# Ordering the layer-1 weight reloads on the SP queue after the Activation queue's scratch stores in a two-layer Strassen-style FFN kernel

A Trainium2 kernel in raw Bass, reviewed for correctness before it was run.

## The reference

~~~python
import numpy as np
import jax
import jax.numpy as jnp
def _softmax(x, axis=-1):
    return jax.nn.softmax(x, axis=axis)
def _gelu(x):
    return jax.nn.gelu(x, approximate=True)
def _silu(x):
    return jax.nn.silu(x)
def _sigmoid(x):
    return jax.nn.sigmoid(x)
def _layernorm(x, axis=-1, eps=1e-05):
    m = jnp.mean(x, axis=axis, keepdims=True)
    v = jnp.var(x, axis=axis, keepdims=True)
    return (x - m) / jnp.sqrt(v + eps)
def _scatter_add(tgt, idx, src, axis=0):
    return tgt.at[idx].add(src)
def _segment_sum(src, seg, n):
    return jax.ops.segment_sum(src, seg, n)
kernel_name = 'mk_adaln_ffn_d2_seqx_r4_91ae7b'
def setup_inputs(seed: int=0):
    np.random.seed(seed)
    _w = jnp.asarray
    def _rec_inputs():
        import jax
        import jax.numpy as jnp
        _rk = jax.random.key(seed)
        x = -0.000125 + 0.9999 * jax.random.normal(jax.random.fold_in(_rk, 1), (32, 64, 1024), jnp.float32)
        _lenS = 64 - jax.random.randint(jax.random.fold_in(_rk, 7), (32,), 0, max(1, 64 // 4) + 1, jnp.int32)
        _lenS2 = 64 - jax.random.randint(jax.random.fold_in(_rk, 8), (32,), 0, max(1, 64 // 4) + 1, jnp.int32)
        cond_128 = 0.0061147 + 1.02565 * jax.random.normal(jax.random.fold_in(_rk, 11), (32, 128), jnp.float32)
        fside_S_0 = -0.022604 + 0.987366 * jax.random.normal(jax.random.fold_in(_rk, 12), (64,), jnp.float32)
        return (x, cond_128, fside_S_0)
    x, cond_128, fside_S_0 = _rec_inputs()
    def _L0_cond_setup():
        import jax, jax.numpy as jnp
        import numpy as np
        from jax import lax
        N, C_IN, L = (32, 64, 1024)
        C_OUT, K, GROUPS = (64, 9, 4)
        C_DIM, PAD, STRIDE = (128, 4, 1)
        key = jax.random.key(seed)
        k1, k2, k3, k4, k5 = jax.random.split(key, 5)
        x = jax.random.normal(k1, (N, C_IN, L), dtype=jnp.float32)
        c = jax.random.normal(k2, (N, C_DIM), dtype=jnp.float32)
        weight = jax.random.normal(k3, (C_OUT, C_IN // GROUPS, K), dtype=jnp.float32)
        c_weight = jax.random.normal(k4, (C_OUT, C_DIM), dtype=jnp.float32)
        bias = jax.random.normal(k5, (C_OUT,), dtype=jnp.float32)
        return {'x': x, 'c': c, 'weight': weight, 'c_weight': c_weight, 'bias': bias}
    _L0_cond_all = _L0_cond_setup()
    _L0_cond_in = {k: v for k, v in _L0_cond_all.items() if k in ('weight', 'c_weight')}
    del _L0_cond_all
    def _L0_ffn_setup():
        import jax, jax.numpy as jnp
        import numpy as np
        RANKS = (8, 16, 32, 64)
        TOPK = 1
        SCALING = 1.0 / 4
        key = jax.random.key(seed)
        ks = jax.random.split(key, 7)
        D_IN, D_OUT, MAX_R, N_RANKS = (1024, 1024, 64, len(RANKS))
        B_, S_ = (4, 512)
        return {'hidden_states': jax.random.normal(ks[0], (B_, S_, D_IN), jnp.float32), 'W': jax.random.normal(ks[1], (D_OUT, D_IN), jnp.float32) * 0.02, 'b': jax.random.normal(ks[2], (D_OUT,), jnp.float32) * 0.02, 'A': jax.random.normal(ks[3], (MAX_R, D_IN), jnp.float32) * 0.02, 'B': jnp.zeros((D_OUT, MAX_R), jnp.float32) + jax.random.normal(ks[4], (D_OUT, MAX_R), jnp.float32) * 0.02, 'gate_w': jax.random.normal(ks[5], (N_RANKS, D_IN), jnp.float32) * 0.02, 'gate_b': jax.random.normal(ks[6], (N_RANKS,), jnp.float32) * 0.02}
    _L0_ffn_all = _L0_ffn_setup()
    _L0_ffn_in = {k: v for k, v in _L0_ffn_all.items() if k in ('W', 'b', 'A', 'B', 'gate_w', 'gate_b')}
    del _L0_ffn_all
    def _L1_cond_setup():
        import jax, jax.numpy as jnp
        import numpy as np
        K = 8
        T = 1.0
        D_EMBD = 128
        IN_C = 64
        OUT_C = 64
        BS = 32
        H = 1024
        HID = 128
        key = jax.random.key(seed)
        ks = jax.random.split(key, 10)
        s = lambda fan_in: 1.0 / np.sqrt(fan_in)
        return {'x': jax.random.normal(ks[0], (BS, IN_C, H), dtype=jnp.float32), 'embedding': jax.random.normal(ks[1], (BS, D_EMBD), dtype=jnp.float32), 'W0': jax.random.normal(ks[2], (D_EMBD, HID), dtype=jnp.float32) * s(D_EMBD), 'b0': jnp.zeros((HID,), dtype=jnp.float32), 'W1': jax.random.normal(ks[3], (HID, HID), dtype=jnp.float32) * s(HID), 'b1': jnp.zeros((HID,), dtype=jnp.float32), 'W2': jax.random.normal(ks[4], (HID, K), dtype=jnp.float32) * s(HID), 'b2': jnp.zeros((K,), dtype=jnp.float32), 'weight': jax.random.normal(ks[5], (K, OUT_C, IN_C, 1), dtype=jnp.float32) * s(IN_C), 'bias_k': jax.random.normal(ks[6], (K, OUT_C), dtype=jnp.float32) * 0.1}
    _L1_cond_all = _L1_cond_setup()
    _L1_cond_in = {k: v for k, v in _L1_cond_all.items() if k in ('W0', 'b0', 'W1', 'b1', 'W2', 'b2', 'weight', 'bias_k')}
    del _L1_cond_all
    def _L1_ffn_setup():
        import jax, jax.numpy as jnp
        import numpy as np
        def sparsemax(z):
            E = z.shape[-1]
            z_sorted = -jnp.sort(-z, axis=-1)
            z_cum = jnp.cumsum(z_sorted, axis=-1)
            k = jnp.arange(1, E + 1, dtype=z.dtype)
            support = 1.0 + k * z_sorted > z_cum
            k_z = jnp.sum(support, axis=-1, keepdims=True)
            tau_sum = jnp.take_along_axis(z_cum, k_z.astype(jnp.int32) - 1, axis=-1)
            tau = (tau_sum - 1.0) / k_z.astype(z.dtype)
            return jnp.maximum(z - tau, 0.0)
        key = jax.random.key(seed)
        ks = jax.random.split(key, 6)
        B, S, D_IN, D_OUT, E, R = (8, 512, 1024, 1024, 8, 16)
        x = jax.random.normal(ks[0], (B, S, D_IN), dtype=jnp.float32)
        W_base = jax.random.normal(ks[1], (D_OUT, D_IN), dtype=jnp.float32) * D_IN ** (-0.5)
        b_base = jax.random.normal(ks[2], (D_OUT,), dtype=jnp.float32) * 0.01
        W_router = jax.random.normal(ks[3], (E, D_IN), dtype=jnp.float32) * D_IN ** (-0.5)
        b_router = jnp.zeros((E,), dtype=jnp.float32)
        lora_A = jax.random.normal(ks[4], (E, D_IN, R), dtype=jnp.float32) * D_IN ** (-0.5)
        lora_B = jnp.zeros((E, R, D_OUT), dtype=jnp.float32)
        return {'x': x, 'W_base': W_base, 'b_base': b_base, 'W_router': W_router, 'b_router': b_router, 'lora_A': lora_A, 'lora_B': lora_B}
    _L1_ffn_all = _L1_ffn_setup()
    _L1_ffn_in = {k: v for k, v in _L1_ffn_all.items() if k in ('W_base', 'b_base', 'W_router', 'b_router', 'lora_A', 'lora_B')}
    del _L1_ffn_all
    return {'x': x, 'cond_128': cond_128, 'fside_S_0': fside_S_0, 'L0_cond_weight': _L0_cond_in['weight'], 'L0_cond_c_weight': _L0_cond_in['c_weight'], 'L0_ffn_W': _L0_ffn_in['W'], 'L0_ffn_b': _L0_ffn_in['b'], 'L0_ffn_A': _L0_ffn_in['A'], 'L0_ffn_B': _L0_ffn_in['B'], 'L0_ffn_gate_w': _L0_ffn_in['gate_w'], 'L0_ffn_gate_b': _L0_ffn_in['gate_b'], 'L1_cond_W0': _L1_cond_in['W0'], 'L1_cond_b0': _L1_cond_in['b0'], 'L1_cond_W1': _L1_cond_in['W1'], 'L1_cond_b1': _L1_cond_in['b1'], 'L1_cond_W2': _L1_cond_in['W2'], 'L1_cond_b2': _L1_cond_in['b2'], 'L1_cond_weight': _L1_cond_in['weight'], 'L1_cond_bias_k': _L1_cond_in['bias_k'], 'L1_ffn_W_base': _L1_ffn_in['W_base'], 'L1_ffn_b_base': _L1_ffn_in['b_base'], 'L1_ffn_W_router': _L1_ffn_in['W_router'], 'L1_ffn_b_router': _L1_ffn_in['b_router'], 'L1_ffn_lora_A': _L1_ffn_in['lora_A'], 'L1_ffn_lora_B': _L1_ffn_in['lora_B']}
def reference(x, cond_128, fside_S_0, L0_cond_weight, L0_cond_c_weight, L0_ffn_W, L0_ffn_b, L0_ffn_A, L0_ffn_B, L0_ffn_gate_w, L0_ffn_gate_b, L1_cond_W0, L1_cond_b0, L1_cond_W1, L1_cond_b1, L1_cond_W2, L1_cond_b2, L1_cond_weight, L1_cond_bias_k, L1_ffn_W_base, L1_ffn_b_base, L1_ffn_W_router, L1_ffn_b_router, L1_ffn_lora_A, L1_ffn_lora_B):
    import jax
    import jax.numpy as jnp
    def _L0_cond_ref(x, c, weight, c_weight, bias):
        import jax, jax.numpy as jnp
        import numpy as np
        from jax import lax
        N, C_IN, L = (32, 64, 1024)
        C_OUT, K, GROUPS = (64, 9, 4)
        C_DIM, PAD, STRIDE = (128, 4, 1)
        out = lax.conv_general_dilated(x, weight, window_strides=(STRIDE,), padding=[(PAD, PAD)], dimension_numbers=('NCH', 'OIH', 'NCH'), feature_group_count=GROUPS)
        ctx = jnp.einsum('nd,od->no', c, c_weight)
        out = out + ctx[:, :, None] + bias[None, :, None]
        return out
    def _L0_ffn_ref(hidden_states, W, b, A, B, gate_w, gate_b):
        import jax, jax.numpy as jnp
        import numpy as np
        RANKS = (8, 16, 32, 64)
        TOPK = 1
        SCALING = 1.0 / 4
        bsz, seq, d_in = hidden_states.shape
        out = jnp.einsum('bsd,od->bso', hidden_states, W) + b
        x = hidden_states.reshape(-1, d_in)
        scores = x @ gate_w.T + gate_b
        probs = jax.nn.softmax(scores, axis=-1)
        routing_weights, selected = jax.lax.top_k(probs, TOPK)
        routing_weights = routing_weights / jnp.sum(routing_weights, axis=-1, keepdims=True)
        lora_outputs = jnp.stack([x @ A[:r, :].T @ B[:, :r].T for r in RANKS], axis=1)
        sel = jnp.take_along_axis(lora_outputs, selected[:, :, None], axis=1)
        final = jnp.sum(sel * routing_weights[:, :, None], axis=1)
        return out + final.reshape(bsz, seq, -1)
    def _L1_cond_ref(x, embedding, W0, b0, W1, b1, W2, b2, weight, bias_k):
        import jax, jax.numpy as jnp
        import numpy as np
        K = 8
        T = 1.0
        D_EMBD = 128
        IN_C = 64
        OUT_C = 64
        BS = 32
        H = 1024
        HID = 128
        h = jax.nn.gelu(embedding @ W0 + b0, approximate=False)
        h = jax.nn.gelu(h @ W1 + b1, approximate=False)
        att = jax.nn.softmax((h @ W2 + b2) / T, axis=-1)
        agg_w = jnp.einsum('bk,koi->boi', att, weight[..., 0])
        agg_b = att @ bias_k
        out = jnp.einsum('boi,bih->boh', agg_w, x) + agg_b[:, :, None]
        return out
    def _L1_ffn_ref(x, W_base, b_base, W_router, b_router, lora_A, lora_B):
        import jax, jax.numpy as jnp
        import numpy as np
        def sparsemax(z):
            E = z.shape[-1]
            z_sorted = -jnp.sort(-z, axis=-1)
            z_cum = jnp.cumsum(z_sorted, axis=-1)
            k = jnp.arange(1, E + 1, dtype=z.dtype)
            support = 1.0 + k * z_sorted > z_cum
            k_z = jnp.sum(support, axis=-1, keepdims=True)
            tau_sum = jnp.take_along_axis(z_cum, k_z.astype(jnp.int32) - 1, axis=-1)
            tau = (tau_sum - 1.0) / k_z.astype(z.dtype)
            return jnp.maximum(z - tau, 0.0)
        base_out = jnp.einsum('bsd,od->bso', x, W_base) + b_base
        logits = jnp.einsum('bsd,ed->bse', x, W_router) + b_router
        weights = sparsemax(logits)
        h = jnp.einsum('bsd,edr->bser', x, lora_A)
        expert_out = jnp.einsum('bser,bse,ero->bso', h, weights, lora_B)
        return base_out + expert_out
    x = x + _L0_ffn_ref(_L0_cond_ref(x, cond_128, L0_cond_weight, L0_cond_c_weight, fside_S_0), L0_ffn_W, L0_ffn_b, L0_ffn_A, L0_ffn_B, L0_ffn_gate_w, L0_ffn_gate_b)
    x = x + _L1_ffn_ref(_L1_cond_ref(x, cond_128, L1_cond_W0, L1_cond_b0, L1_cond_W1, L1_cond_b1, L1_cond_W2, L1_cond_b2, L1_cond_weight, L1_cond_bias_k), L1_ffn_W_base, L1_ffn_b_base, L1_ffn_W_router, L1_ffn_b_router, L1_ffn_lora_A, L1_ffn_lora_B)
    return x
_drawn_inputs = setup_inputs
def setup_inputs(seed=0):
    import zlib
    import numpy as np
    out = dict(_drawn_inputs(seed))
    spreads = {'L1_cond_b0': (0.0, 0.473),
     'L1_cond_b1': (0.0, 0.334),
     'L1_cond_b2': (0.0, 0.276),
     'L1_ffn_b_router': (0.0, 0.8),
     'L1_ffn_lora_B': (0.0, 0.1)}
    factors = {'L0_ffn_b': 28.623, 'L0_ffn_gate_b': 40.536, 'L1_cond_bias_k': 8.0, 'L1_ffn_b_base': 64.0}
    for name, (base, spread) in spreads.items():
        noise = np.random.default_rng([zlib.crc32(name.encode()), seed]).standard_normal(out[name].shape)
        drawn = base * np.exp(spread * noise) if base else spread * noise
        out[name] = jnp.asarray(drawn.astype(out[name].dtype))
    for name, factor in factors.items():
        out[name] = (out[name] * factor).astype(out[name].dtype)
    return out
~~~

## The kernel before

This version failed with a data race:

~~~text
RaceCondition: Single-core race (core 0)
READ(lb_scratch) without proper synchronization with prior op WRITE(lb_scratch) that updates prep_stored0 to 272, but this READ only waited on prep_stored0 >= 256. Both are SDMA packets (numbered per (queue, engine) ring, over the whole run, in the order their producers registered them): prior is packets on HWDGE queue of Activation (qActDynamicHW) engines 0,1,2,3,4,5,6,7,8,9,10,11,12,13,14,15 (#76 on engine 0); current is packets on HWDGE queue of SP (qSPDynamicHW) engines 0,1,2,3,4,5,6,7,8,9,10,11,12,13,14,15 (#129 on engine 0): different DMA queues, and nothing but a waited semaphore orders [cut]
Prior Instruction I-1447 : ACT DMACopy wait:S[prep_lo]>=33 out=[dt.float32@lb_scratch_set:[[1024, 128], [1, 464]]] in=[dt.float32@stg_hi_set:[[1856, 128], [1, 464]]] queue=qActDynamicHW mode=Copy oob_is_err=True cce_op=AluOpType.bypass single_packet=False ant_dge_precooked=True  update:S[prep_stored0]+=16
Current Instruction I-293 :  SP DMACopy wait:S[c22_done]>=8 out=[dt.float32@lb_hi_set:[[1024, 128], [1, 1024]]] in=[dt.float32@lb_scratch_set:[[1024, 128], [1, 1024]]] queue=qSPDynamicHW mode=Copy oob_is_err=True cce_op=AluOpType.bypass single_packet=False ant_dge_precooked=True  update:S[lb_loaded]+=16
~~~

Parts that the change does not touch are left out, as marked.

~~~python
from contextlib import ExitStack
import numpy as np
import concourse.bass as bass
from concourse import mybir
F32 = mybir.dt.float32
F32R = mybir.dt.float32r
ALU = mybir.AluOpType
ACT = mybir.ActivationFunctionType
AX_X = mybir.AxisListType.X
P = 128
NB, CH, D = 32, 64, 1024
TILES = NB * CH // P
PAIRS = TILES // 2
NCH = D // P
HK = NCH // 2
BANK = 512
GROUPS, TAPS, PAD = 4, 9, 4
GC = CH // GROUPS
POS = P // GC
QB = D // POS
QX = QB + 1
TOEP = 2 * POS + POS - 1
RANK = 64
RANKS = (8, 16, 32, 64)
HID0 = RANK + len(RANKS)
BIAS_HI, BIAS_LO = 64, 96
ROWS0 = BIAS_LO + 1
EXP, ER = 8, 16
HID1 = EXP * ER + EXP
W0COLS, W1COLS = D + HID0, D + HID1
HALF = (432, 464)
PLAIN = (W0COLS - 2 * HALF[0], W1COLS - 2 * HALF[1])
REST = (D - 2 * HALF[0], D - 2 * HALF[1])
HMAX, PMAX = max(HALF), max(PLAIN)
# ... lines 35 to 38 left out
SLOTS = 7
P1, P2, P3, P4, P5, P6, P7 = range(7)
KMIX = 8
OQ = P // (2 * KMIX)
MIXES = CH // OQ
EMB = 128
WARM, WARM_WEIGHTS = 7, 6
PK_C = 0
PK_CW = PK_C + NB
# ... lines 48 to 51 left out
PACK = PK_B0 + 2
RW_FS = 0
RW_GB = RW_FS + CH
RW_B2 = RW_GB + len(RANKS)
RW_RB = RW_B2 + KMIX
ROW = RW_RB + EXP
PREP_JOBS = ((), ((0, B11), (2, B21)), ((3, B22), (0, T1)), ((1, T3), (3, T2)), ((2, T4),))
PREP_BASE = 5 * HK
PREP_STEPS = PREP_BASE + 7
PREP_FIRST, PREP_LAST = 1, 6
PREP_A_PAIR = 5
STAGES = 4
def prep_jobs_before(step):
    done = min(step, PREP_BASE)
    n = done // 5 * 7 + (0, 0, 2, 4, 6)[done % 5]
# ... lines 67 to 69 left out
def build(nc, x, xblk, toep, wcat0, bcat0, bias0, wcat1, bcat1, b_base, pack, rows, mixw, bias_k, out):
    x_t = x.rearrange("(t n) c h -> t (n c) h", n=2)
    out_t = out.rearrange("(t n) c h -> t (n c) h", n=2)
    def scratch(name, shape):
        return nc.dram_tensor(name, shape, F32, kind="Internal").ap()
# ... lines 75 to 81 left out
    with ExitStack() as ctx:
        def sb(name, shape, dt=F32):
            return ctx.enter_context(nc.sbuf_tensor(name, shape, dt))
        def bank(name):
            return ctx.enter_context(nc.psum_tensor(name, [P, BANK], F32))
        def sem(name):
            return ctx.enter_context(nc.semaphore(name))
# ... lines 89 to 130 left out
        with nc.sbuf_tensor("w_raw", [P, NCH, W0COLS], F32) as w_raw:
            pass
        s_hi = sb("s_hi", [P, 4, HK, P], F32R)
        s_lo = sb("s_lo", [P, 4, HK, P], F32R)
        praw = sb("praw", [P, TILES * P])
        stg_hi = sb("stg_hi", [P, STAGES, HMAX], F32R)
        stg_lo = sb("stg_lo", [P, STAGES, HMAX], F32R)
        b_x, b_y, b_z, b_w = bank("b_x"), bank("b_y"), bank("b_z"), bank("b_w")
        b_p = [bank("b_p0"), bank("b_p1")]
        b_m, b_u = bank("b_m"), bank("b_u")
        s_pk, s_rw, s_bk, s_mixw = sem("s_pk"), sem("s_rw"), sem("s_bk"), sem("s_mixw")
        s_filt = [sem(f"s_filt{g}") for g in range(GROUPS)]
        s_lb, s_bias0, s_bbase = sem("s_lb"), sem("s_bias0"), sem("s_bbase")
        w_loaded = [sem(f"w_loaded{k}") for k in range(NCH)]
        ctx_loaded, agg_loaded = sem("ctx_loaded"), sem("agg_loaded")
        blk_loaded = [sem("blk_loaded0"), sem("blk_loaded1")]
        x_loaded = [sem(f"x_loaded{q}") for q in range(4)]
        x_stored = [sem(f"x_stored{q}") for q in range(4)]
        slot_loaded = [sem(f"slot_loaded{i}") for i in range(SLOTS)]
        wp_loaded, lb_loaded = sem("wp_loaded"), sem("lb_loaded")
        ctx_stored, aggb_stored, agg_stored = sem("ctx_stored"), sem("aggb_stored"), sem("agg_stored")
        prep_raw = sem("prep_raw")
        prep_stored = [sem(f"prep_stored{i}") for i in range(STAGES)]
        whi_done, wlo_done = sem("whi_done"), sem("wlo_done")
        t_sum = sem("t_sum")
        thi_done = [sem(f"thi_done{i}") for i in range(SLOTS)]
        tlo_done = [sem(f"tlo_done{i}") for i in range(SLOTS)]
        lbhi_done, lblo_done, bias_split = sem("lbhi_done"), sem("lblo_done"), sem("bias_split")
        ahi_done = [sem(f"ahi_done{i}") for i in range(4)]
        alo_done = [sem(f"alo_done{i}") for i in range(4)]
        s_sum = sem("s_sum")
        shi_done = [sem(f"shi_done{i}") for i in range(4)]
        slo_done = [sem(f"slo_done{i}") for i in range(4)]
        uthi_done, uthi_second, utlo_done = sem("uthi_done"), sem("uthi_second"), sem("utlo_done")
        prep_hi, prep_lo, prep_sum = sem("prep_hi"), sem("prep_lo"), sem("prep_sum")
        mix_done, sum_done = sem("mix_done"), sem("sum_done")
        dense0_done = sem("dense0_done")
        pl_done = sem("pl_done")
        p_done = [sem(f"p{i + 1}_done") for i in range(7)]
        c11_done, c12_done, c21_done, c22_done = sem("c11_done"), sem("c12_done"), sem("c21_done"), sem("c22_done")
        q_done = [sem("q0_done"), sem("q1_done")]
        took_p1, took_p5, took_u2, took_w = sem("took_p1"), sem("took_p5"), sem("took_u2"), sem("took_w")
        fin11, fin12, fin21, fin22 = sem("fin11"), sem("fin12"), sem("fin21"), sem("fin22")
        finq = [sem("finq0"), sem("finq1")]
        x_biased = [sem(f"x_biased{q}") for q in range(4)]
        gate_op, gate_max, exp_done = sem("gate_op"), sem("gate_max"), sem("exp_done")
        gated, ut_done = sem("gated"), sem("ut_done")
        consts = sem("consts")
        ctx_mm, ctx_sum = sem("ctx_mm"), sem("ctx_sum")
        mlp_mm, mlp_h = sem("mlp_mm"), sem("mlp_h")
        att_op, att_exp, att_t, att_copied = sem("att_op"), sem("att_exp"), sem("att_t"), sem("att_copied")
        att_diag_done = sem("att_diag_done")
        agg_mm, agg_zero, agg_read = sem("agg_mm"), sem("agg_zero"), sem("agg_read")
        aggb_mm, aggb_copied = sem("aggb_mm"), sem("aggb_copied")
        block = ctx.enter_context(nc.Block())
        LAST = 2 * PAIRS - 1
        GATE0, GATE1 = 7, 6
        N_CONSTS = 9 + EXP
        CONVS = 2 * TILES
        def hi(part):
            return part.bitcast(F32)
        def region(q, l):
            return q // 2, *((0, HALF[l]) if q % 2 == 0 else (HALF[l], D))
        def slot_b(part, i, l):
            return part[:, i, :, 0:HALF[l]]
        def raw_block(kc, i):
            h = HALF[0]
            return w_raw[:, kc + HK * (i // 2), h * (i % 2):h * (i % 2) + h]
        def prep_block(i):
            return praw[:, HMAX * i:HMAX * i + HMAX]
        def prep_job(step, n):
            if step < PREP_BASE:
                kc = step // 5
                i, slot = PREP_JOBS[step % 5][n]
                return HMAX * i, HMAX, wb_d[:, slot, :, kc, :]
            if step < PREP_BASE + 3:
                at = HMAX * (2 * (step - PREP_BASE - 1) + n)
                return at, HMAX, wp_d[:, :, at:at + HMAX]
            at = HMAX * (2 * (step - PREP_BASE - 4) + n)
            width = min(HMAX, D - at)
            return at, width, lb_d[:, :, at:at + width]
        def prep_sums_needed(step):
            done = min(step, PREP_BASE)
            return done // 5 * 4 + (0, 0, 1, 3, 4)[done % 5]
        def prep_loads(step):
            done = min(step // 5 + 1, HK) * 32
            return done + 16 * (step >= PREP_BASE) + 16 * (step >= PREP_BASE + 3)
        def a_free(eng, op, g):
            if g == 1:
                eng.wait_ge(dense0_done, 1 + op // 2)
            elif g > 1:
                if op == A11:
                    eng.wait_ge(p_done[P1], g - 1)
                if op == A12:
                    eng.wait_ge(p_done[P2], g - 1)
                if op == A21:
                    eng.wait_ge(pl_done, 2 * g)
                if op == A22:
                    eng.wait_ge(p_done[P4], g - 1)
        S_ORDER = (S1, S3, S2, S4)
        @block.sync
        def _(sp):
            def load_blocks(T):
                if T < TILES:
                    sp.dma_start(blk[T % 2][:, :], xblk[T]).then_inc(blk_loaded[T % 2], 16)
                elif T < 2 * TILES:
                    sp.dma_start(blk[T % 2][:, 0:D], x1_t[T - TILES]).then_inc(blk_loaded[T % 2], 16)
            def load_rows(g):
                if g <= LAST:
                    l = layer(g)
                    src = (ctx_d, aggb_d)[l].rearrange("(g n) c -> g (n c)", n=4)[g - PAIRS * l]
                    sp.dma_start(ctx_row[:, :, :].rearrange("p t c -> p (t c)"),
                                 src.partition_broadcast(P)).then_inc(ctx_loaded, 16)
            def load_agg(g):
                if PAIRS <= g <= LAST:
                    t = 2 * (g - PAIRS)
                    sp.dma_start(agg[:, :, :], agg_d[t:t + 2].rearrange("t p c -> p t c")).then_inc(agg_loaded, 16)
            def load_w(k):
                sp.dma_start(w_raw[:, k, :], wcat0[:, k, :]).then_inc(w_loaded[k], 16)
            def load_x(q, g):
                l = layer(g)
                s, a, b = region(q, l)
                sp.dma_start(xs[s][:, a:b], (x_t, x1_t)[l][2 * (g - PAIRS * l) + s][:, a:b]).then_inc(x_loaded[q], 16)
            def store_x(q, g):
                l = layer(g)
                s, a, b = region(q, l)
                sp.dma_start((x1_t, out_t)[l][2 * (g - PAIRS * l) + s][:, a:b], xs[s][:, a:b]).then_inc(x_stored[q], 16)
            def stored(q, g):
                sp.wait_ge(x_stored[q], 16 * (g + 1))
            sp.dma_start(pk[:, :], pack).then_inc(s_pk, 16)
            load_blocks(0)
            for g in range(GROUPS):
                src = bass.AP(toep.tensor, g * GC * TOEP * GC, [[TOEP * GC, GC], [GC, POS], [1, 2 * P]])
                sp.dma_start(filt[:, g, :], src).then_inc(s_filt[g], 16)
            for k in range(4):
                load_w(k)
            sp.wait_ge(ctx_sum, 1)
            sp.dma_start(ctx_d, ctx_sb[:, :]).then_inc(ctx_stored, 16)
            load_blocks(1)
            for k in range(4, NCH):
                load_w(k)
            sp.dma_start(bias_raw[BIAS_HI:ROWS0, :], bias0).then_inc(s_bias0, 16)
            sp.dma_start(xs[1][:, :], bcat0).then_inc(s_lb, 16)
            load_x(0, 0)
            load_x(1, 0)
            sp.wait_ge(mix_done, 2)
            load_blocks(2)
            sp.wait_ge(ctx_stored, 16)
            sp.wait_ge(sum_done, 4)
            load_rows(1)
            load_blocks(3)
            sp.wait_ge(bias_split, 1)
            sp.dma_start(mixw_sb[:, :, :], mixw).then_inc(s_mixw, 16)
            sp.wait_ge(lblo_done, 1)
            load_x(2, 0)
            load_x(3, 0)
            sp.wait_ge(aggb_copied, 1)
            sp.dma_start(aggb_d, aggb_sb[:, :]).then_inc(aggb_stored, 16)
            sp.wait_ge(fin11, 1)
            store_x(0, 0)
            sp.wait_ge(fin12, 1)
            sp.wait_ge(finq[0], 1)
            store_x(1, 0)
            sp.wait_ge(mix_done, 6)
            load_blocks(4)
            stored(0, 0)
            load_x(0, 1)
            stored(1, 0)
            load_x(1, 1)
            sp.wait_ge(fin21, 1)
            store_x(2, 0)
            sp.wait_ge(fin22, 1)
            sp.wait_ge(finq[1], 1)
            store_x(3, 0)
            sp.wait_ge(agg_read, 4)
            sp.dma_start(agg_d.rearrange("t p c -> p t c"),
                         praw[:, :].rearrange("p (t c) -> p t c", c=P)).then_inc(agg_stored, 16)
            sp.wait_ge(mix_done, 8)
            load_blocks(5)
            sp.wait_ge(sum_done, 8)
            load_rows(2)
            stored(2, 0)
            load_x(2, 1)
            stored(3, 0)
            load_x(3, 1)
            sp.wait_ge(aggb_stored, 16)
            for g in range(1, LAST + 1):
                if g > 1:
                    sp.wait_ge(fin22, g)
                    sp.wait_ge(finq[1], g)
                    store_x(3, g - 1)
                    sp.wait_ge(fin12, g)
                    store_x(1, g - 1)
                    stored(3, g - 1)
                    stored(1, g - 1)
                    if g == PAIRS:
                        for q in (0, 1, 3, 2):
                            load_x(q, g)
                    else:
                        load_x(3, g)
                        load_x(1, g)
                if g == PAIRS - 1:
                    sp.wait_ge(pl_done, 2 * PAIRS)
                    for part, half in ((wp_hi, 0), (wp_lo, 1)):
                        sp.dma_start(hi(part[:, :, :].rearrange("p k c -> p (k c)")), wp_d[half]).then_inc(wp_loaded, 16)
                    for i, product in ((B11, P1), (B21, P2)):
                        sp.wait_ge(p_done[product], g)
                        for part, half in ((wb_hi, 0), (wb_lo, 1)):
                            sp.dma_start(hi(part[:, i, :, :]), wb_d[half, i]).then_inc(slot_loaded[i], 16)
                if g < LAST:
                    sp.wait_ge(mix_done, 2 * (2 * g + 2) + 2)
                    load_blocks(2 * g + 4)
                if g == PAIRS - 1:
                    for i, product in ((T4, P4), (T1, P5)):
                        sp.wait_ge(p_done[product], g)
                        for part, half in ((wb_hi, 0), (wb_lo, 1)):
                            sp.dma_start(hi(part[:, i, :, :]), wb_d[half, i]).then_inc(slot_loaded[i], 16)
                sp.wait_ge(fin11, g + 1)
                store_x(0, g)
                stored(0, g)
                if g < LAST and g + 1 != PAIRS:
                    load_x(0, g + 1)
                if g < LAST:
                    sp.wait_ge(mix_done, 2 * (2 * g + 3) + 2)
                    load_blocks(2 * g + 5)
                    if g == PAIRS - 2:
                        sp.wait_ge(agg_stored, 16)
                    load_agg(g + 2)
                    sp.wait_ge(sum_done, 2 * (2 * g + 3) + 2)
                    load_rows(g + 2)
                if g == PAIRS - 1:
                    sp.dma_start(bbase, b_base.partition_broadcast(P)).then_inc(s_bbase, 16)
                    sp.wait_ge(p_done[P6], g)
                    for part, half in ((wb_hi, 0), (wb_lo, 1)):
                        sp.dma_start(hi(part[:, T2, :, :]), wb_d[half, T2]).then_inc(slot_loaded[T2], 16)
                sp.wait_ge(fin21, g + 1)
                store_x(2, g)
                stored(2, g)
                if g < LAST and g + 1 != PAIRS:
                    load_x(2, g + 1)
                if g == PAIRS - 1:
                    for i, product in ((T3, P7), (B22, P3)):
                        sp.wait_ge(p_done[product], g)
                        for part, half in ((wb_hi, 0), (wb_lo, 1)):
                            sp.dma_start(hi(part[:, i, :, :]), wb_d[half, i]).then_inc(slot_loaded[i], 16)
                    sp.wait_ge(c12_done, g + 1)
                    sp.wait_ge(c22_done, g + 1)
                    for part, half in ((lb_hi, 0), (lb_lo, 1)):
                        sp.dma_start(hi(part[:, :]), lb_d[half]).then_inc(lb_loaded, 16)
            sp.wait_ge(fin22, LAST + 1)
            sp.wait_ge(finq[1], LAST + 1)
            store_x(3, LAST)
            sp.wait_ge(fin12, LAST + 1)
            sp.wait_ge(finq[0], LAST + 1)
            store_x(1, LAST)
            for q in range(4):
                stored(q, LAST)
        @block.gpsimd
        def _(pool):
            pool.memset(ones[:, :], 1.0).then_inc(consts, 1)
            pool.memset(ident[:, :], 0.0).then_inc(consts, 1)
            pool.wait_ge(consts, 2)
            pool.affine_select(out=ident[:, :], in_=ident[:, :], compare_op=ALU.not_equal, fill=1.0, base=0,
                               pattern=[[-1, P]], channel_multiplier=1).then_inc(consts, 1)
            pool.affine_select(out=diag[:, :], in_=ones[:, 0:2 * OQ], compare_op=ALU.is_ge, fill=0.0, base=0,
                               pattern=[[-KMIX, 2 * OQ]], channel_multiplier=1).then_inc(consts, 1)
            pool.wait_ge(consts, 4)
            pool.affine_select(out=diag[:, :], in_=diag[:, :], compare_op=ALU.is_ge, fill=0.0, base=KMIX - 1,
                               pattern=[[KMIX, 2 * OQ]], channel_multiplier=-1).then_inc(consts, 1)
            for k in range(EXP):
                pool.memset(inv_k[:, k:k + 1], 1.0 / (k + 1)).then_inc(consts, 1)
            pool.memset(keep[:, 0:1], 1.0).then_inc(consts, 1)
            pool.wait_ge(consts, N_CONSTS - 3)
            pool.memset(hi(ut_lo[RANK:P, :, :]), 0.0).then_inc(consts, 1)
            pool.wait_ge(consts, N_CONSTS - 2)
            pool.memset(hi(ut_lo[BIAS_HI:BIAS_HI + 1, :, :]), 1.0).then_inc(consts, 1)
            pool.wait_ge(consts, N_CONSTS - 1)
            pool.memset(hi(ut_lo[BIAS_LO:BIAS_LO + 1, :, :]), 1.0).then_inc(consts, 1)
            pool.wait_ge(consts, N_CONSTS)
            pool.wait_ge(lbhi_done, 1)
            pool.tensor_tensor(lb_lo[BIAS_LO:ROWS0, :], bias_raw[BIAS_LO:ROWS0, :], hi(lb_lo[BIAS_LO:ROWS0, :]),
                               ALU.subtract).then_inc(bias_split, 1)
            pool.wait_ge(bias_split, 1)
            for kc in range(HK):
                pool.wait_ge(wlo_done, 2 * (kc + HK) + 1)
                pool.tensor_tensor(raw_block(kc, 0), raw_block(kc, 1), raw_block(kc, 0), ALU.subtract).then_inc(t_sum, 1)
                pool.tensor_tensor(raw_block(kc, 1), raw_block(kc, 3), raw_block(kc, 1), ALU.subtract).then_inc(t_sum, 1)
                pool.wait_ge(t_sum, 4 * kc + 2)
                pool.tensor_tensor(raw_block(kc, 3), raw_block(kc, 3), raw_block(kc, 0), ALU.subtract).then_inc(t_sum, 1)
                pool.wait_ge(t_sum, 4 * kc + 3)
                pool.tensor_tensor(raw_block(kc, 2), raw_block(kc, 2), raw_block(kc, 3), ALU.subtract).then_inc(t_sum, 1)
            for i in (T1, T2, T3, T4):
                pool.wait_ge(tlo_done[i], HK)
            pool.memset(praw[:, :], 0.0).then_inc(agg_zero, 1)
            def sums(g):
                n = 4 * (g - 1)
                pool.wait_ge(alo_done[A21], g + 1)
                pool.wait_ge(alo_done[A22], g + 1)
                pool.tensor_tensor(mixed[:, A22, :, :], mixed[:, A21, :, :], mixed[:, A22, :, :], ALU.add).then_inc(s_sum, 1)
                pool.wait_ge(alo_done[A11], g + 1)
                pool.wait_ge(s_sum, n + 1)
                pool.tensor_tensor(mixed[:, A21, :, :], mixed[:, A11, :, :], mixed[:, A21, :, :], ALU.subtract).then_inc(s_sum, 1)
                pool.wait_ge(s_sum, n + 2)
                pool.tensor_tensor(mixed[:, A11, :, :], mixed[:, A22, :, :], mixed[:, A11, :, :], ALU.subtract).then_inc(s_sum, 1)
                pool.wait_ge(alo_done[A12], g + 1)
                pool.wait_ge(s_sum, n + 3)
                pool.tensor_tensor(mixed[:, A12, :, :], mixed[:, A12, :, :], mixed[:, A11, :, :], ALU.subtract).then_inc(s_sum, 1)
            def prep(step):
                j = prep_jobs_before(step)
                jobs = prep_jobs_before(step + 1) - j
                for n in range(jobs):
                    at, width, _ = prep_job(step, n)
                    stage = (j + n) % STAGES
                    pool.wait_ge(prep_hi, j + n + 1)
                    pool.tensor_tensor(stg_lo[:, stage, 0:width], praw[:, at:at + width], hi(stg_hi[:, stage, 0:width]),
                                       ALU.subtract).then_inc(prep_lo, 1)
                if step >= PREP_BASE or jobs == 0:
                    return
                pool.wait_ge(prep_lo, j + jobs)
                n = step // 5 * 4
                if step % 5 == 1:
                    pool.tensor_tensor(prep_block(0), prep_block(1), prep_block(0), ALU.subtract).then_inc(prep_sum, 1)
                if step % 5 == 2:
                    pool.tensor_tensor(prep_block(1), prep_block(3), prep_block(1), ALU.subtract).then_inc(prep_sum, 1)
                    pool.wait_ge(prep_sum, n + 2)
                    pool.tensor_tensor(prep_block(3), prep_block(3), prep_block(0), ALU.subtract).then_inc(prep_sum, 1)
                if step % 5 == 3:
                    pool.wait_ge(prep_sum, n + 3)
                    pool.tensor_tensor(prep_block(2), prep_block(2), prep_block(3), ALU.subtract).then_inc(prep_sum, 1)
            def add_base(q, g):
                if PAIRS <= g <= LAST:
                    s, a, b = region(q, 1)
                    pool.wait_ge(x_loaded[q], 16 * (g + 1))
                    pool.tensor_tensor(xs[s][:, a:b], xs[s][:, a:b], bbase[:, a:b], ALU.add).then_inc(x_biased[q], 1)
            sums(1)
            for g in range(1, LAST + 1):
                if g == PAIRS:
                    pool.wait_ge(s_bbase, 16)
                    for q in (0, 1, 3, 2):
                        add_base(q, g)
                else:
                    add_base(2, g)
                    add_base(3, g)
                    add_base(1, g)
                if PREP_FIRST <= g <= PREP_LAST:
                    for step in range(PREP_A_PAIR * (g - PREP_FIRST), min(PREP_A_PAIR * (g - PREP_FIRST + 1), PREP_STEPS)):
                        prep(step)
                if g + 1 != PAIRS:
                    add_base(0, g + 1)
                if g < LAST:
                    sums(g + 1)
        @block.scalar
        def _(act):
            def split_w(k):
                i = (B11, B21)[k // HK]
                h = HALF[0]
                act.wait_ge(w_loaded[k], 16)
                act.copy(wb_hi[:, i:i + 2, k % HK, 0:h],
                         w_raw[:, k, 0:2 * h].rearrange("p (i c) -> p i c", i=2)).then_inc(whi_done, 1)
                act.copy(wp_hi[:, k, 0:PLAIN[0]], w_raw[:, k, 2 * h:]).then_inc(whi_done, 1)
            def split_t(i, block_, first=0):
                for kc in range(HK):
                    act.wait_ge(t_sum, 4 * kc + first)
                    act.copy(wb_hi[:, i, kc, 0:HALF[0]], raw_block(kc, block_)).then_inc(thi_done[i], 1)
            def gelu(m):
                act.wait_ge(mlp_mm, m + 1)
                act.activation(hg[:, m, :], b_u[:, NB * m:NB * m + NB], ACT.Gelu,
                               bias=pk[:, PK_B0 + m:PK_B0 + m + 1]).then_inc(mlp_h, 1)
            def split_a(op, g):
                T = 2 * g + op // 2
                if layer(g) == 0:
                    act.wait_ge(sum_done, 2 * T + 2)
                else:
                    act.wait_ge(sum_done, 2 * T + 1 + op % 2)
                a_free(act, op, g)
                act.copy(a_hi[:, op, :, :], mixed[:, op, :, :]).then_inc(ahi_done[op], 1)
            S_AT = {S1: A22, S2: A11, S3: A21, S4: A12}
            S_USER = {S1: P5, S2: P6, S3: P7, S4: P3}
            def split_s(i, g):
                act.wait_ge(s_sum, 4 * (g - 1) + S_ORDER.index(i) + 1)
                if g > 1:
                    act.wait_ge(p_done[S_USER[i]], g - 1)
                act.copy(s_hi[:, i, :, :], mixed[:, S_AT[i], :, :]).then_inc(shi_done[i], 1)
            def split_ut(T):
                s, g = T % 2, T // 2
                act.wait_ge(ut_done, T + 1)
                if g > 0:
                    act.wait_ge((c12_done, c22_done)[s], g)
                act.copy(ut_hi[:, s, :], b_u[:, P * s:P * s + P]).then_inc(uthi_done, 1)
                if T < TILES:
                    act.copy(ut_lo[0:RANK, s, :], b_u[0:RANK, P * s:P * s + P]).then_inc(uthi_second, 1)
            def gate_exp(T):
                if T < TILES:
                    act.wait_ge(gate_max, T + 1)
                    act.activation(ex[:, :], sc[:, 0:4], ACT.Exp, bias=st[:, 0:1],
                                   accum_out=st[:, 1:2]).then_inc(exp_done, 1)
            def prep_store(step):
                j = prep_jobs_before(step)
                for n in range(prep_jobs_before(step + 1) - j):
                    _, width, dst = prep_job(step, n)
                    stage = (j + n) % STAGES
                    act.wait_ge(prep_lo, j + n + 1)
                    act.dma_start(dst[0], hi(stg_hi[:, stage, 0:width])).then_inc(prep_stored[stage], 16)
                    act.dma_start(dst[1], hi(stg_lo[:, stage, 0:width])).then_inc(prep_stored[stage], 16)
            def prep(step):
                if step > PREP_STEPS:
                    return
                if step > 0:
                    prep_store(step - 1)
                if step == PREP_STEPS:
                    return
                j = prep_jobs_before(step)
                jobs = prep_jobs_before(step + 1) - j
                if jobs == 0:
                    act.wait_ge(agg_stored, 16)
                    if j:
# ... lines 547 to 556 left out
                    else:
                        act.dma_start(praw[:, 0:D], bcat1).then_inc(prep_raw, 16)
                for n in range(jobs):
                    at, width, _ = prep_job(step, n)
                    stage = (j + n) % STAGES
                    act.wait_ge(prep_raw, prep_loads(step))
                    if prep_sums_needed(step):
                        act.wait_ge(prep_sum, prep_sums_needed(step))
                    if j + n >= STAGES:
                        act.wait_ge(prep_stored[stage], 32 * ((j + n) // STAGES))
                    act.copy(stg_hi[:, stage, 0:width], praw[:, at:at + width]).then_inc(prep_hi, 1)
            act.dma_start(rw[:, :], rows.partition_broadcast(P)).then_inc(s_rw, 16)
            act.dma_start(bk[:, :], bias_k).then_inc(s_bk, 16)
# ... lines 570 to 639 left out
        def _(dve):
# ... lines 641 to 684 left out
            S_AT = {S1: A22, S2: A11, S3: A21, S4: A12}
# ... lines 686 to 1141 left out
_OUT = (NB, CH, D)
# ... lines 1143 to 1167 left out
def kernel(**inputs):
# ... lines 1169 to 1172 left out
    for name, a in _layout(inputs).items():
        a = np.ascontiguousarray(a)
        arrays[f"in_{name}"] = a
        aps[name] = nc.dram_tensor(f"in_{name}", a.shape, mybir.dt.from_np(a.dtype), kind="ExternalInput").ap()
    out = nc.dram_tensor("out_dram", _OUT, F32, kind="ExternalOutput").ap()
# ... lines 1178 to 1180 left out
~~~

## The change

While layer 0 runs, the kernel splits the layer-1 weights into high and low parts on ScalarE and GpSimd and stores them through four staging slots to DRAM scratch. In the last layer-0 pair, SP reloads `wp_d`, `wb_d` and `lb_d` into the weight buffers that layer 0 has finished with. The change makes SP wait, before the first of those reloads, until each `prep_stored[stage]` semaphore has reached the total for every job that used its slot. That places all reloads after all scratch stores.

~~~diff
--- before.py
+++ after.py
@@ -329,8 +329,11 @@
                     else:
                         load_x(3, g)
                         load_x(1, g)
                 if g == PAIRS - 1:
+                    jobs = prep_jobs_before(PREP_STEPS)
+                    for stage in range(STAGES):
+                        sp.wait_ge(prep_stored[stage], 32 * len(range(stage, jobs, STAGES)))
                     sp.wait_ge(pl_done, 2 * PAIRS)
                     for part, half in ((wp_hi, 0), (wp_lo, 1)):
                         sp.dma_start(hi(part[:, :, :].rearrange("p k c -> p (k c)")), wp_d[half]).then_inc(wp_loaded, 16)
                     for i, product in ((B11, P1), (B21, P2)):
~~~

## The check

The check is the build for the chip, then a run in the instruction-level simulator with its race detector on. The run must end, and the outputs must be finite and agree with the reference within bounds. The ways it can end:

A. it passes
B. a data race: two accesses to the same memory (SBUF, PSUM or DRAM) that nothing orders, a PSUM bank conflict among them
C. a semaphore race: a wait that different increments can meet, or an increment or clear that is not ordered with a wait and can change what the wait sees
D. deadlock or hang: instructions wait on each other for ever, whether the build finds the cycle, the simulator stops, or the run times out
E. NaN or inf turns up in an output or on the way
F. wrong values: finite, but they differ from the reference by more than the check allows
G. a read of memory that was never written or still holds another tile's data, or an access out of bounds
H. the build refuses the kernel: no space, an operand or instruction that the hardware rules do not allow, or a check of the builder such as low-precision accumulation
I. the chip stops the program with an error

## The review, before the run

**The race being closed.** The writers of `lb_d`, `wp_d` and `wb_d` are the two `act.dma_start(dst[...])` calls in `prep_store`. Each adds 16 to `prep_stored[stage]`. The readers are SP DMAs at `g == PAIRS - 1`, which is g = 7. Previously SP knew of earlier stores in a slot through ScalarE's slot-reuse wait `32 * ((j + n) // STAGES)`. For job 32 that wait is 256, which is the number in the report.

**Counts.**
- The block part is 4 × 7 = 28 jobs.
- The plain part is 8 × 232 = 1856 = 4 × 464 columns, so 4 jobs.
- `lb` has 1024 columns, split 464 + 464 + 96, so 3 jobs.
- The total is 35. The report confirms it: job 32 waits `prep_lo>=33`, is 464 wide, writes `lb_scratch` and takes `prep_stored0` to 8 × 32 + 16 = 272.
- `len(range(stage, 35, 4))` is 9, 9, 9, 8, so the waits are 288, 288, 288, 256.
- These are the exact final totals. No partial set of increments can satisfy them, and neither DMA of a pair is missed. No clear of these semaphores is shown.

**Coverage.** The waits precede the `wp_d` loads, and every `wb_d` and `lb_d` load follows later in SP program order. Stage 3 is included, although no later job reuses that slot after job 31.

**Deadlock, the place that deserves the least trust.** ScalarE must issue the last store without needing anything SP does after the new wait.
- `prep(step)` stores the previous step. The last `lb` job is in step 25, so its store is issued by `prep(26)`.
- Pool runs five steps per pair over g = 1..6, so steps 25 and 26 fall in g = 6. The guard `if step > PREP_STEPS: return` suggests ScalarE's calls run past 27, though its call sites are hidden.
- By the wait, SP has loaded x for pair 7. Blocks 16 and 17, rows 8 and agg 8 were loaded in its g = 6 trip.
- Among the loads SP still withholds are layer-1 weights, `bbase`, x for pair 8, blocks 18 onward, rows 9 and agg 9. These serve pair 8 and later.
- The prep chain needs only `agg_stored`, `prep_raw`, `prep_hi`, `prep_lo`, `prep_sum` and `prep_stored`. SP supplies `agg_stored` much earlier.
- Pool's g = 6 trip does not wait for `s_bbase`; that wait comes at g = 8.
- SP already waited here for `pl_done >= 16`, which is pair 7's plain products. No cycle is visible.

**Buffer reuse in the reload.**
- `wp_hi/lo` wait for `pl_done`.
- Each `wb` slot waits for its own product at `p_done >= 7`, which counts from pair 1 and so covers pair 7.
- `lb_hi/lo` wait for `c12_done` and `c22_done >= 8`. `split_ut` uses the same pair as the last readers of `ut`, so the q products should precede them.

**Layer boundary.**
- At g = 8 all four x regions are stored and waited before `load_x(q, 8)`. The move from 432 to 464 columns is therefore safe.
- `load_blocks` reads `x1_t` tiles whose `x_stored` waits SP has passed.
- Pool's `add_base` waits for `x_loaded[q] >= 16 * (g + 1)`. The loads it needs depend on `fin` signals of earlier products.

**Build.** `prep_jobs_before` and `STAGES` are module-level names, and the added instructions are four ordinary waits. No memory is added.

**Numerics and remaining risk.** The arithmetic is unchanged and keeps high/low splits. The earlier run stopped near the end of layer 0, so layer-1 ordering and final values are not demonstrated by it. Much of the ScalarE code and all of the TensorE and VectorE loops are hidden.

A 0.64, B 0.13, C 0.02, D 0.06, E 0.01, F 0.09, G 0.02, H 0.02, I 0.01

Forecast: A

## The result

The version failed with a semaphore race.

~~~text
SemaphoreRace: The program ends on core 0 but no engine of the core is ordered after these semaphore increments. Wait for each on core 0 before the program ends (a plain Pool drain also waits for Pool's own DMAs):
  semaphore $143 prep_raw: Activation (I-1476) (incremented it to 176)
~~~

## The repair

A later version passed the same check. Against the failing version:

~~~diff
--- before.py
+++ after.py
@@ -51,19 +51,19 @@
 PK_B0 = PK_W2 + KMIX
 PACK = PK_B0 + 2
 RW_FS = 0
 RW_GB = RW_FS + CH
 RW_B2 = RW_GB + len(RANKS)
 RW_RB = RW_B2 + KMIX
 ROW = RW_RB + EXP
 PREP_JOBS = ((), ((0, B11), (2, B21)), ((3, B22), (0, T1)), ((1, T3), (3, T2)), ((2, T4),))
 PREP_BASE = 5 * HK
-PREP_STEPS = PREP_BASE + 7
+PREP_STEPS = PREP_BASE + 6
 PREP_FIRST, PREP_LAST = 1, 6
 PREP_A_PAIR = 5
 STAGES = 4
 def prep_jobs_before(step):
     done = min(step, PREP_BASE)
     n = done // 5 * 7 + (0, 0, 2, 4, 6)[done % 5]
     return n + (0, 0, 2, 4, 4, 6, 7, 7)[max(step - PREP_BASE, 0)]
 def layer(g):
     return g // PAIRS
~~~

## Why

**The fault.** It lies in the line `PREP_STEPS = PREP_BASE + 7` together with the `if jobs == 0:` branch of ScalarE's `prep`. It does not lie in the added waits. `D` is 1024 and `P` is 128, so `HK` is 4, `PREP_BASE` is 20 and `PREP_STEPS` is 27. ScalarE therefore runs steps 0 to 26.

**Which steps have no jobs.** The job count of a step is `prep_jobs_before(step + 1) - j`. The table in the repair's context is `(0, 0, 2, 4, 4, 6, 7, 7)`, indexed by `step - PREP_BASE`.

- Steps 20 and 23 have no jobs. Steps 21, 22, 24 and 25 have 2, 2, 2 and 1.
- Step 26 has 7 − 7 = 0.
- Steps 0, 5, 10 and 15 also have none, because the first entry of `PREP_JOBS` is empty.

A step without jobs serves as a load step. `if jobs == 0:` waits for `agg_stored` and then loads `praw`, incrementing `prep_raw`. Steps 0, 5, 10, 15, 20 and 23 are real load steps. Step 26 is only the tail, yet its zero job count sends it down the same branch.

**The arithmetic.** `prep_loads` says what the loads should add up to: 4 × 32 + 16 + 16 = 160. That is also the largest value any visible wait on `prep_raw` asks for, at steps 24 and 25. The message names an Activation increment to 176, which is 160 + 16, one DMA more.

The increment matches the final `else:`, `act.dma_start(praw[:, 0:D], bcat1).then_inc(prep_raw, 16)`. After it, step 26 has no jobs, so its `for n in range(jobs)` loop issues no wait. The call with `step == PREP_STEPS` stores nothing and returns. The program ends with that increment ordered before no engine.

**Why it appears now.** The previous version has the same constant, so it carried the same load. It stopped first on the `lb_scratch` race. With that ordered, the run reached the check at the end of the program.

**The repair.** It changes one constant, `PREP_STEPS = PREP_BASE + 6`.

- ScalarE's `prep(26)` now runs `prep_store(25)`, meets `step == PREP_STEPS` and returns before the `jobs == 0` branch. The stray load is gone, and `prep_raw` ends at 160, which steps 24 and 25 wait for.
- `prep_jobs_before(26)` is 28 + 7 = 35, as `prep_jobs_before(27)` was, so the added `prep_stored` waits keep 288, 288, 288 and 256.
- GpSimd loses only step 26, which had no work.

This cures the cause, since the useless transfer is removed. A closing `wait_ge(prep_raw, 176)` would probably answer the message but keep the transfer (not run). The repair leaves the added `prep_stored` waits in place, and that version passed the check with them.

**Not settled.** Lines 547 to 556 are left out, so the choice of the `bcat1` branch at step 26 is inferred from the +16 and from the printed `else:`. ScalarE's call sites are left out as well.

## On a chip

Probably no wrong result: the stray DMA rewrites part of `praw`, which no visible later line reads, and it is issued in the same `prep` call as the last scratch stores, for which the layer-1 weight reloads still have to wait. Formally nothing orders its landing before the program ends, and the Trainium skill's page "DMA: Bandwidth & Descriptors" requires a DMA semaphore to be 0 at first use, so a late increment could disturb a following program. This rests on the code and that page; no chip run is shown.

## The review in hindsight

The review checked that the prep chain can finish, but not that its semaphores are all consumed. It wrote "The prep chain needs only `agg_stored`, `prep_raw`, `prep_hi`, `prep_lo`, `prep_sum` and `prep_stored`" and treated `prep_raw` purely as something to be waited for. It never set the increments against the waits, as it had done for `prep_stored`.

The pieces were in its own text: "The last `lb` job is in step 25" and "steps 25 and 26 fall in g = 6". So step 26 has zero jobs. `prep_job` confirms this, since at step 26 `at` would be 1856, beyond `D`.

The printed `if jobs == 0:` branch issues a DMA that increments `prep_raw`, while `prep_loads` never exceeds 160. Asking what step 26 does on ScalarE would have raised the suspicion, although a guard in the lines left out could have answered it. Instead C was given 0.02.

The verdicts on the added waits, the count of 35 jobs and the absence of a deadlock are consistent with the later passing run.

## What to carry to other kernels

When a change removes an early failure, audit what the earlier run never reached, including the check at the program's end that some engine is ordered after every DMA's semaphore increment. For each DMA semaphore, compare the final total of increments with the largest wait. Where a schedule marks a kind of step by an empty job list, walk its last index by hand: a tail step with no jobs may take the load branch and issue a transfer that nobody awaits.
